# A change to a kernel

A Trainium2 kernel in raw Bass. Each change is traced through the code before it is run; then its result is given, and at the end why.

## The inputs

The reference program's inputs, by name, type and shape:

~~~text
L0_attn_hidden_states: float32 [4, 512, 512]
L0_attn_in_proj_w: float32 [2368, 512]
L0_attn_conv_w: float32 [1280, 1, 4]
L0_attn_conv_b: float32 [1280]
L0_attn_dt_bias: float32 [64]
L0_attn_A_log: float32 [64]
L0_attn_D: float32 [64]
L0_attn_norm_w: float32 [1024]
L0_attn_out_proj_w: float32 [512, 1024]
L0_ffn_SU_ug: float32 [512]
L0_ffn_SU_dp: float32 [2048]
L0_ffn_Wscale_ug: float32 [4096]
L0_ffn_Wscale_dp: float32 [512]
L0_ffn_W_up: float32 [2048, 512]
L0_ffn_W_gate: float32 [2048, 512]
L0_ffn_W_down: float32 [512, 2048]
~~~

## The kernel

This version passes the check below. Parts that the changes do not touch are left out, as marked.

~~~python
from contextlib import ExitStack
import math
import numpy as np
import concourse.bass as bass
from concourse import mybir
F32 = mybir.dt.float32
F32R = mybir.dt.float32r
ALU = mybir.AluOpType
ACT = mybir.ActivationFunctionType
P = 128
BATCH, SEQ, HID = 4, 512, 512
TOK = BATCH * SEQ
NT = TOK // P
KH = HID // P
FF = 2048
CH = 256
NC = FF // CH
# ... lines 18 to 24 left out
NCK = SEQ // P
# ... lines 26 to 28 left out
P_SUG, P_SUD, P_ALOG, P_DTB, P_D, P_CW, P_CB, P_NW, P_WDP, P_END = _c
PASSES = ((0, 0), (0, 1), (1, 0))
def wait(eng, sem, value):
    if isinstance(value, int) and value <= 0:
        return
    eng.wait_ge(sem, value)
# ... lines 35 to 48 left out
def program(nc, x, wug, wsc, wdn, win, wout, cst, par, out):
    ug_s = nc.dram_tensor("ug_split", [NC, P, 2 * KH * 2 * CH], F32, kind="Internal").ap()
    dn_s = nc.dram_tensor("dn_split", [NC, P, 2 * 2 * HID], F32, kind="Internal").ap()
    in_s = nc.dram_tensor("in_split", [NIN + 1, P, 2 * HID], F32, kind="Internal").ap()
    out_s = nc.dram_tensor("out_split", [NB, P, 2 * HID], F32, kind="Internal").ap()
    mid_s = nc.dram_tensor("down_half", [FB, P, HID], F32, kind="Internal").ap()
    cum_m = nc.dram_tensor("cum_move", [NB, 2 * HPB, SEQ], F32, kind="Internal").ap()
    cum_s = nc.dram_tensor("cum_stay", [2, SEQ // 64, HEADS, 64], F32, kind="Internal").ap()
    with ExitStack() as ctx:
        res = ctx.enter_context(nc.sbuf_tensor("res", [P, NT, HID], F32))
        cs = ctx.enter_context(nc.sbuf_tensor("cs", [P, C_END], F32))
        pr = ctx.enter_context(nc.sbuf_tensor("pr", [P, P_WDP], F32))
        sug = ctx.enter_context(nc.sbuf_tensor("sug", [P, KH], F32))
        sud = ctx.enter_context(nc.sbuf_tensor("sud", [P, FB], F32))
        acol = ctx.enter_context(nc.sbuf_tensor("acol", [P, 1], F32))
        i2r = ctx.enter_context(nc.sbuf_tensor("i2r", [P, HEADS], F32R))
        ones = ctx.enter_context(nc.sbuf_tensor("ones", [P, P], F32))
        xn = ctx.enter_context(nc.sbuf_tensor("xn", [P, TPG, HID], F32))
        with nc.sbuf_tensor("raw", [P, 2, KH, 2 * CH], F32) as raw:
            pass
        fxT = ctx.enter_context(nc.sbuf_tensor("fxT", [P, 2, KH, SEQ], F32R))
        with nc.sbuf_tensor("draw", [P, 2, 2, HID], F32) as draw:
            pass
        wi = [ctx.enter_context(nc.sbuf_tensor(f"wi{i}", [P, 2, KH, P], F32R)) for i in range(2)]
        with nc.sbuf_tensor("last", [P, 2, HID], F32) as last:
            pass
        with nc.sbuf_tensor("parts", [P, 3, 2, HID], F32R) as parts:
            pass
        wj = [ctx.enter_context(nc.sbuf_tensor(f"wj{i}", [P, 2, KH, P], F32R)) for i in range(3)]
        xT = ctx.enter_context(nc.sbuf_tensor("xT", [P, 2, KH, SEQ], F32R))
        sc = ctx.enter_context(nc.sbuf_tensor("sc", [P, NC, 4], F32))
# ... lines 80 to 83 left out
        banks = [ctx.enter_context(nc.psum_tensor(f"bank{i}", [P, 512], F32)) for i in range(8)]
        s = dict(res=res, cs=cs, pr=pr, sug=sug, sud=sud, acol=acol, i2r=i2r, ones=ones, xn=xn, banks=banks, raw=raw, draw=draw,
# ... lines 86 to 88 left out
def rsqrt(eng, ch, y, v, t, scale=1.0):
    I32 = mybir.dt.int32
    ch.step(eng.tensor_scalar(v, v, scale, EPS, ALU.mult, ALU.add))
# ... lines 92 to 94 left out
    ch.step(eng.tensor_scalar(y.bitcast(I32), y.bitcast(I32), -1.0, float(0x5F3759DF), ALU.mult, ALU.add))
    for i in range(4):
# ... lines 97 to 100 left out
        ch.step(eng.scalar_tensor_tensor(y, t, 1.5, y, ALU.add, ALU.mult))
# ... lines 102 to 111 left out
def roots(dve, st, mv, ch):
    ch.sync()
    mean, var, d, rstd = (mv[:, i, :] for i in range(4))
    ch.done(dve.tensor_tensor(mean, st[:, :, 1], st[:, :, 4], ALU.add))
    ch.done(dve.tensor_tensor(var, st[:, :, 2], st[:, :, 5], ALU.add))
# ... lines 117 to 119 left out
    ch.step(dve.scalar_tensor_tensor(var, var, 1.0 / HID, d, ALU.mult, ALU.add))
    yield from rsqrt(dve, ch, rstd, var, d)
def begin(nc, s, x, wug, wsc, wdn, win, wout, cst, par, ug_s, dn_s, in_s, out_s, mid_s):
    res, cs, pr, banks, xn, sug, sud, raw, draw, last, parts, fxT, wi, wj, sc = (
        s[n] for n in "res cs pr banks xn sug sud raw draw last parts fxT wi wj sc".split())
# ... lines 125 to 143 left out
    with ExitStack() as ctx:
        def sb(name, shape, dt=F32):
            return ctx.enter_context(nc.sbuf_tensor(f"b_{name}", shape, dt))
        def sem(name):
            return ctx.enter_context(nc.semaphore(f"b_{name}"))
        xT = [s["xT"], sb("xT1", [P, 2, KH, SEQ], F32R)]
# ... lines 150 to 152 left out
        sil, hf = sb("sil", [P, 2, SEQ]), sb("hf", [P, 2, SEQ])
        hb = sb("hb", [P, 2, 2, 2, SEQ], F32R)
# ... lines 155 to 160 left out
        s_par, s_c, s_ex, s_x0, s_x1, s_x, s_sc = (sem(n) for n in "par c ex x0 x1 x sc".split())
# ... lines 162 to 169 left out
        H, I = cs[:, C_H:C_H + P], cs[:, C_I4:C_I4 + P]
# ... lines 171 to 187 left out
        def untransformed(key):
            kind, c, k = key
            return (raw if kind == "ug" else draw)[:, c % 2, k, :]
# ... lines 191 to 214 left out
        def _(sp):
            def fetch(c):
# ... lines 217 to 220 left out
                sp.dma_start(raw[:, c % 2].rearrange("p k n -> p (k n)"), wug[c]).then_inc(s_fr[c % 2], 16)
# ... lines 222 to 237 left out
            def keep_block(m):
                _, dst, at = mixer_block(m)
                low_done(sp, m)
                sp.dma_start(dst[at], msp[:, m % 2].rearrange("p h n -> p (h n)").bitcast(F32)).then_inc(s_ms[m % 2], 16)
# ... lines 242 to 254 left out
            sp.dma_start(pr[:], par[:, 0:P_WDP]).then_inc(s_par, 16)
# ... lines 256 to 314 left out
        def _(pool):
            def butterflies(c, second):
                r = raw[:, c % 2]
                if not second:
                    pool.wait_ge(s_fr[c % 2], 16 * (c // 2 + 1))
                    wait(pool, s_fb, 4 * (c - 1))
                    for n, op in enumerate((ALU.add, ALU.subtract)):
                        pool.tensor_tensor(t1[:, n::2, :], r[:, 0::2, :], r[:, 1::2, :], op).then_inc(s_fb, 1)
                else:
                    pool.wait_ge(s_fb, 4 * (c - 1) + 2)
                    for n, op in enumerate((ALU.add, ALU.subtract)):
# ... lines 326 to 355 left out
        def _(pe):
# ... lines 357 to 366 left out
            def turn(key, after=0):
# ... lines 368 to 379 left out
                to = turn_bank(key)
                if kind == "x":
                    pe.wait_ge(s_row, TPG * c + k + 1)
                    for n in range(KH):
                        ins = pe.transpose(to[:, ck(n)], xn[:, k, ck(n)], I)
                elif key in halves:
                    n, slot, _ = halves[key]
                    pe.wait_ge(s_pl, n + 1)
                    for h in range(2):
                        ins = pe.matmul(to[:], Hr[:], parts[:, slot, h, :], start=(h == 0), stop=(h == 1))
                elif kind == "ug":
                    pe.wait_ge(*((s_fb, 4 * c) if c else (s_b0, 4)))
                    ins = pe.matmul(to[:], H, raw[:, c % 2, k, :], start=True, stop=True)
                else:
                    pe.wait_ge(s_dr[c % 2], 16 * (c // 2 + 1))
                    ins = pe.matmul(to[:], H, draw[:, c % 2, k, :], start=True, stop=True)
# ... lines 396 to 472 left out
        def _(act):
# ... lines 474 to 476 left out
            def turn(key):
                kind, c, k = key
                act.wait_ge(s_tm, turns[key] + 1)
                frm = turn_bank(key)[:]
                if kind == "x":
                    ins = act.copy(turned[c][:, 0, :, ck(k)], frm.rearrange("p (k n) -> p k n", k=KH))
                elif kind == "ug":
                    if k == 0:
                        wait(act, s_us, 16 * (c - 1))
                    ins = act.activation(wu[c % 2][:, 0, k, :], frm, ACT.Copy, scale=sug[:, k:k + 1])
                else:
                    if k == 0:
                        wait(act, s_ds, 16 * (c - 1))
                    ins = act.activation(wd[c % 2][:, 0, k, :], frm, ACT.Copy, scale=sud[:, 2 * c + k:2 * c + k + 1])
                ins.then_inc(s_th, 1)
            def rows(c, ts=range(TPG)):
# ... lines 493 to 495 left out
                for t in ts:
                    at = TPG * (0, 1, 1, 0)[c] + t
                    act.activation(xn[:, t, :], res[:, TPG * (0, 1, 2, 0)[c] + t, :], ACT.Identity,
                                   bias=mv[:, 1, at:at + 1], scale=mv[:, 3, at:at + 1]).then_inc(s_row, 1)
            def silu(n, j):
                act.wait_ge(s_u, 4 * n + j + 1)
                wait(act, s_h, 2 * n - 1 + j)
                act.activation(sil[:, j, :], U[j][:], ACT.Silu, scale=sc[:, n // 2, j:j + 1]).then_inc(s_sil, 1)
            def hidden_high(n, j):
                act.wait_ge(s_h, 2 * n + j + 1)
                wait(act, s_d, TPG * (n - 1))
                act.copy(hb[:, n % 2, 0, j, :], hf[:, j, :]).then_inc(s_hi, 1)
            def high_block(m):
                _, dst, at = mixer_block(m)
                act.wait_ge(s_mr[m % 2], 16 * (m // 2 + 1))
                wait(act, s_ms[m % 2], 16 * (m // 2))
                act.activation(msp[:, m % 2, 0, :], mraw[:, m % 2, :], ACT.Copy,
                               scale=1.0 if dst is in_s else pr[:, P_NW + at:P_NW + at + 1]).then_inc(s_mhi, 1)
# ... lines 514 to 525 left out
            act.activation(s["acol"][:], pr[:, P_ALOG:P_ALOG + 1], ACT.Exp).then_inc(s_ex, 1)
# ... lines 527 to 546 left out
            for n in range(UNITS - 1):
                keys = unit_turns(n)
                silu(n, 0)
# ... lines 550 to 554 left out
                silu(n, 1)
# ... lines 556 to 563 left out
                for j in range(2):
                    hidden_high(n, j)
# ... lines 566 to 570 left out
            silu(UNITS - 1, 0)
            silu(UNITS - 1, 1)
            high_blocks(UNITS - 1)
            rows(3, (0, 1))
            hidden_high(UNITS - 1, 0)
            rows(3, (2, 3))
            hidden_high(UNITS - 1, 1)
# ... lines 578 to 580 left out
        def _(dve):
# ... lines 582 to 589 left out
            def turn(key):
                kind, c, k = key
                dve.wait_ge(s_th, turns[key] + 1)
                frm = turn_bank(key)[:]
                if kind == "x":
                    ins = dve.tensor_tensor(turned[c][:, 1, :, ck(k)], frm.rearrange("p (k n) -> p k n", k=KH),
                                            turned[c][:, 0, :, ck(k)].bitcast(F32), ALU.subtract)
                elif kind == "ug":
                    to = wu[c % 2]
                    ins = dve.scalar_tensor_tensor(to[:, 1, k, :], frm, sug[:, k:k + 1], to[:, 0, k, :].bitcast(F32),
                                                   ALU.mult, ALU.subtract)
                else:
                    to = wd[c % 2]
                    ins = dve.scalar_tensor_tensor(to[:, 1, k, :], frm, sud[:, 2 * c + k:2 * c + k + 1], to[:, 0, k, :].bitcast(F32),
# ... lines 604 to 611 left out
            def hidden(n, j):
                dve.wait_ge(s_sil, 2 * n + j + 1)
                dve.wait_ge(s_u, 4 * n + j + 3)
                wait(dve, s_hi, 2 * n - 1 + j)
                wait(dve, s_lo, 2 * n - 1 + j)
                dve.scalar_tensor_tensor(hf[:, j, :], U[2 + j][:], sc[:, n // 2, 2 + j:3 + j], sil[:, j, :],
                                         ALU.mult, ALU.mult).then_inc(s_h, 1)
            def hidden_low(n, j):
                dve.wait_ge(s_hi, 2 * n + j + 1)
                dve.tensor_tensor(hb[:, n % 2, 1, j, :], hf[:, j, :], hb[:, n % 2, 0, j, :].bitcast(F32),
                                  ALU.subtract).then_inc(s_lo, 1)
            def add(n, ts=range(TPG)):
                for t in ts:
                    dve.wait_ge(s_d, TPG * n + t + 1)
                    r = res[:, TPG * (n % 2) + t, :]
                    dve.tensor_tensor(r, down_bank(n, t)[:], r, ALU.add).then_inc(s_acc, 1)
            def low_block(m):
                if m > NIN:
# ... lines 630 to 632 left out
                    dve.scalar_tensor_tensor(msp[:, m % 2, 1, :], mraw[:, m % 2, :], pr[:, nw:nw + 1],
# ... lines 634 to 636 left out
            dve.tensor_reduce(eight[:], I.rearrange("p (a i) -> p i a", i=PQ), mybir.AxisListType.X, ALU.add).then_inc(s_c, 1)
            dve.tensor_scalar(sug[:], pr[:, P_SUG:P_SUG + KH], 1.0 / math.sqrt(HID), None, ALU.mult).then_inc(s_c, 1)
            dve.tensor_scalar(sud[:], pr[:, P_SUD:P_SUD + FB], 0.5 / math.sqrt(FF), None, ALU.mult).then_inc(s_c, 1)
# ... lines 640 to 648 left out
            for n, op in enumerate((ALU.add, ALU.subtract)):
                dve.tensor_tensor(t1[:, n::2, :], raw[:, 0, 0::2, :], raw[:, 0, 1::2, :], op).then_inc(s_b0, 1)
            dve.wait_ge(s_b0, 2)
            for n, op in enumerate((ALU.add, ALU.subtract)):
                dve.tensor_tensor(raw[:, 0, 2 * n:2 * n + 2, :], t1[:, 0:2, :], t1[:, 2:4, :], op).then_inc(s_b0, 1)
# ... lines 654 to 671 left out
            for n in range(UNITS - 1):
# ... lines 673 to 686 left out
                hidden(n, 0)
# ... lines 688 to 690 left out
                hidden(n, 1)
                hidden_low(n, 0)
                hidden_low(n, 1)
                for key in keys[3]:
                    turn(key)
                if n:
                    add(n - 1)
# ... lines 698 to 707 left out
            for t in range(TPG):
                add(n - 1, (t,))
# ... lines 710 to 713 left out
            hidden(n, 0)
            low_blocks(n)
            hidden(n, 1)
            hidden_low(n, 0)
            hidden_low(n, 1)
            turn(("x", 3, 0))
            turn(("x", 3, 1))
            add(n, (0, 1))
            turn(("x", 3, 2))
            turn(("x", 3, 3))
            add(n, (2, 3))
def mixer(nc, s, ug_s, dn_s, wsc, in_s, out_s, cum_m, cum_s, out):
    res, cs, pr, banks, ones, acol, i2r, xn, xT, fxT, win, wj, sc = (
        s[n] for n in "res cs pr banks ones acol i2r xn xT fxT wi wj sc".split())
    s_g, s_wi, s_wj, s_in = s["gate"], s["wi_full"], s["wj_full"], s["projected"]
    LCONV = 2 + NB
    LGATE = 1 + NB
    QL = 64
    NK = SEQ // QL
    NS = NK - 1
    NPC = SEQ // P
# ... lines 735 to 739 left out
    ITEMS = BATCH + 2
    order = [BI_DT, BI_B, BI_C] + [i for b in range(NB) for i in (NB + b, b)]
    with ExitStack() as ctx:
        def sb(name, shape, dt=F32):
            return ctx.enter_context(nc.sbuf_tensor(f"m_{name}", shape, dt))
        def sem(name):
            return ctx.enter_context(nc.semaphore(f"ms_{name}"))
# ... lines 747 to 749 left out
        hf, hb = xn[:, 2:4, :], sb("hb", [P, 2, 2, SEQ], F32R)
        cv = sb("cv", [P, SEQ])
        xc, zs = sb("xc", [P, 2, SEQ]), sb("zs", [P, 2, SEQ])
        GT, Cf = sb("GT", [P, SEQ]), sb("Cf", [P, SEQ])
        Bf = GT
        du, aS = sb("du", [P, SEQ]), sb("aS", [P, SEQ], F32R)
# ... lines 756 to 760 left out
        L = sb("L", [P, 2, 4, SEQ])
        dw, dl, de, dtf = (L[:, 0, i, :] for i in range(4))
        mvg, stn = sb("mvg", [P, SEQ], F32R), sb("stn", [P, QUADS, P], F32R)
        xd, sta = sb("xd", [P, NPC, P]), sb("sta", [P, NS, P])
        ex, y = sb("ex", [P, SEQ]), sb("y", [P, 2, SEQ])
        low = y[:, 0, 0:P]
        yh = sb("yh", [P, 4, 2, SEQ], F32R)
        acc, ss = sb("acc", [P, TPG, HID]), sb("ss", [P, SEQ])
        rr = sb("rr", [P, 3 * TPG])
        i2x = sb("i2x", [P, 2, P], F32R)
        (s_xn, s_tr, s_xhi, s_xlo, s_pev, s_rw, s_cv, s_xcv, s_e, s_ln, s_cu, s_ah, s_ce, s_xe, s_w,
         s_nu, s_dw, s_dt, s_as, s_dg, s_G, s_B, s_D, s_gt, s_bt, s_dd, s_X, s_xp, s_A, s_L,
         s_xd, s_mv, s_mp, s_Y, s_S, s_st, s_O, s_E, s_ex, s_y, s_z, s_yf, s_ss, s_yh, s_yl, s_V, s_v,
         s_op, s_oa, s_fin, s_own, s_po, s_z0, s_c0, s_sq, s_kp, s_ix, s_ld, s_wo, s_wd, s_out) = (sem(n) for n in (
             "xn tr xhi xlo pev rw cv xcv e ln cu ah ce xe w nu dw dt as dg G B D gt bt dd X xp A L "
             "xd mv mp Y S st O E ex y z yf ss yh yl V v op oa fin own po z0 c0 sq kp ix ld wo wd out").split())
# ... lines 777 to 779 left out
        PB, A, Y, X, S, F = banks[0], banks[1], banks[2], banks[3], banks[4:6], banks[6:8]
        O = S[0]
        I = cs[:, C_I4:C_I4 + P]
# ... lines 783 to 787 left out
            return slice(k * QL, (k + 1) * QL)
        def half(e):
            return slice(HALF * e, HALF * (e + 1))
        def beside_bank(i, t):
            return (S[0], S[1], A if i < BATCH else Y, X)[t]
        def turned(i):
            return xT if i == BATCH else fxT
        def before_item(i):
            return TPG * (i - 1 if i < BATCH else i - 2)
        def opens(at):
            return at % NC == 0 and at < NC * BATCH
        def closes(at):
            return at % NC == NC - 1 and at < NC * BATCH - 1
        def beside_tile(i, t):
            return xn[:, t % 2, :] if i < ITEMS - 1 else L[:, 0, t, :]
        def end_bank(t):
            return (PB, A, X, Y)[t]
# ... lines 805 to 811 stand in the diff
        def kind_of(n):
            return (0, 2, 1, 3)[n % 4]
        def up_slot(n):
            k = n - 4 * NC * BATCH
            if k < 0:
                return wj[n % 3], s_wj[n % 3], 16 * (n // 3 + 1)
            i = k % 5
            loads = k // 5 + 1 + (NIN * BATCH // 2 if i > 2 else len(range((n - k + i) % 3, n - k, 3)))
            return ((wj + win)[(n - k + i) % 3 if i < 3 else i], (s_wj + s_wi)[(n - k + i) % 3 if i < 3 else i], 16 * loads)
        def last_pair(q, b):
            pair = NPAIR * q + (b - 3) // 2
            return pair if b % 2 and 0 <= pair < NPAIR * BATCH else -1
        block = ctx.enter_context(nc.Block())
        @block.sync
        def _(sp):
            def load_in(m):
                wait(sp, s_in, m - 1)
                sp.dma_start(win[m % 2][:].rearrange("p h k n -> p (h k n)").bitcast(F32), in_s[order[m % NIN]]).then_inc(s_wi[m % 2], 16)
            def load_up(n):
# ... lines 831 to 837 left out
                to, loaded, _ = up_slot(n)
                first = kind_of(n) * P
                src = ug_s[n // 4 % NC].rearrange("p (k n) -> p k n", n=2 * CH)[:, :, first:first + P]
                sp.dma_start(to[:].rearrange("p h k m -> p (h k) m").bitcast(F32), src).then_inc(loaded, 16)
# ... lines 842 to 873 left out
            for q in range(ITEMS):
# ... lines 875 to 915 left out
                if q >= 2:
                    g = beside(q)
                    for t in range(TPG):
                        sp.wait_ge(s_acc, TPG * (NC * (q + 1) - 1) + t + 1)
                        sp.dma_start(out[g * SEQ + t * P:g * SEQ + (t + 1) * P], res[:, TPG * g + t, :]).then_inc(s_out, 16)
            sp.wait_ge(s_out, 16 * TPG * BATCH)
        @block.tensor
        def _(pe):
            def in_proj(q, n, half=None):
                m = NIN * q + n
                w = win[m % 2]
                to = bank_of(q, n)
                if half == 1:
                    in_part(to, w, (2, 3)).then_inc(s_in, 1)
                    return
                pe.wait_ge(s_wi[m % 2], 16 * (m // 2 + 1))
                wait(pe, s_xlo, TPG * q)
                if q == 0 and n < 4:
                    pass
                elif n == 0:
                    pe.wait_ge(s_pev, LGATE * q)
                elif n == 1 or q == 0 and n == 4:
                    pe.wait_ge(s_pev, LGATE * q + 1)
                elif n < 5:
                    pe.wait_ge(s_cv, LCONV * q + n - 1)
                elif n % 2:
                    pe.wait_ge(s_pev, LGATE * q + (n - 1) // 2)
                else:
                    pe.wait_ge(s_cv, LCONV * q + n // 2 + 1)
                if half == 0:
                    in_part(to, w, (0, 1))
                else:
                    in_part(to, w, range(KH)).then_inc(s_in, 1)
            def in_part(to, w, ks):
                for k in ks:
                    for i, (a, b) in enumerate(PASSES):
                        ins = pe.matmul(to[:], w[:, a, k, :], xT[:, b, k, :], start=(k == 0 and i == 0), stop=(k == KH - 1 and i == 2))
                return ins
            def turn_tile(q, i):
# ... lines 955 to 959 left out
                for k in range(KH):
                    ins = pe.transpose(PB[:, ck(k)], xn[:, i % 2, ck(k)], I)
# ... lines 962 to 978 left out
            def half_up(n, to, ks=range(KH)):
                w, loaded, count = up_slot(n)
                item = n // (4 * NC)
                frm = turned(item)
# ... lines 983 to 988 left out
                for k in ks:
                    for i, (a, b) in enumerate(PASSES):
                        ins = pe.matmul(to[:], w[:, a, k, :], frm[:, b, k, :], start=(k == 0 and i == 0), stop=(k == KH - 1 and i == 2))
# ... lines 992 to 1057 left out
            def decay(q, b, j):
# ... lines 1059 to 1062 left out
                pe.matmul(A[:], stn[:, j, :], mvg[:], start=True, stop=True).then_inc(s_A, 1)
            def x_rows(q, b):
                pe.wait_ge(s_xcv, LCONV * q + 2 + b + 1)
# ... lines 1066 to 1069 left out
                for i in range(NPC):
                    ins = pe.transpose(X[:, ck(i)], xc[:, b % 2, ck(i)], I)
                ins.then_inc(s_X, 1)
            def ydiag(q, b):
# ... lines 1074 to 1078 left out
                for k in range(NK):
                    for j in range(QUADS):
                        ins = pe.matmul(Y[32 * j:32 * j + 32, cq(k)], xp[:, k, 32 * j:32 * j + 32], L[:, b % 2, j, cq(k)],
                                        start=True, stop=True)
                ins.then_inc(s_Y, 1)
            def new_states(q, b):
                pe.wait_ge(s_xd, NB * q + b + 1)
                if b == 0:
                    pe.wait_ge(s_bt, q + 1)
                    wait(pe, s_fxlo, TPG * q)
                else:
                    pe.wait_ge(s_z, NB * q + b)
                    if b == 1:
                        wait(pe, s_v, q)
                for k in range(NS):
                    i, at = k // 2, half(k % 2)
                    ins = pe.matmul(S[k % 2][:, ck(i)], Bt[at, i, :], xd[at, i, :], start=True, stop=True)
                ins.then_inc(s_S, 1)
            def times_start(q, b):
                pe.wait_ge(s_ix, NB * q + b + 1)
                pe.wait_ge(s_xd, NB * q + b + 1)
                pe.matmul(X[:], i2x[:, b % 2, :], aS[:], start=True, stop=True).then_inc(s_E, 1)
            def from_states(q, b):
                pe.wait_ge(s_st, NB * q + b + 1)
                for k in range(1, NK):
                    ins = pe.matmul(O[:, cq(k)], sta[:, k - 1, :], Cf[:, cq(k)], start=True, stop=True)
                ins.then_inc(s_O, 1)
            def products(q):
                pe.wait_ge(s_xcv, LCONV * q + 2)
                wait(pe, s_fxlo, TPG * q)
                for k in range(NK):
                    for e in range(2):
# ... lines 1111 to 1123 stand in the diff
                          start=True, stop=True).then_inc(s_dgx, 1)
            def turn_d(q):
                pe.wait_ge(s_w, q + 1)
                wait(pe, s_y, NB * q)
                for i, rows in enumerate((dtf, de)):
                    for k in range(NPC):
                        at = HEADS * (NPC * i + k)
                        ins = pe.transpose(Y[:, at:at + HEADS], rows[0:HEADS, ck(k)], cs[0:HEADS, C_I4:C_I4 + HEADS])
                ins.then_inc(s_D, 1)
            in_proj(0, 1)
            up0(0)
# ... lines 1135 to 1145 stand in the diff
            for q in range(BATCH):
                more = q < BATCH - 1
                for b in range(NB):
                    at = NC * q + b
                    end = b == NB - 1
                    pair = last_pair(q, b)
                    x_rows(q, b)
                    decay(q, b, 0)
# ... lines 1154 to 1163 stand in the diff
                        in_proj(q, 5, 1)
                        decay(q, b, 2)
                        new_states(q, b)
                        decay(q, b, 3)
                        up0(at)
                    else:
                        down(at - 1, 0, last_pair(q, b - 1) + 1)
                        if end:
                            turn_tile(q + 1, 0)
                        down(at - 1, 1)
                        decay(q, b, 1)
                        down(at - 1, 2)
                        if end:
                            turn_tile(q + 1, 1)
                        decay(q, b, 2)
                        down(at - 1, 3)
# ... lines 1180 to 1184 left out
                        if not end:
                            in_proj(q, 5 + 2 * b)
                    if b:
                        new_states(q, b)
# ... lines 1189 to 1193 left out
                    if end and more:
                        in_proj(q + 1, 0)
# ... lines 1196 to 1201 left out
                    if not end:
                        in_proj(q, 6 + 2 * b)
                    elif more:
                        in_proj(q + 1, 1)
# ... lines 1206 to 1214 left out
                in_proj(q + 1, 2)
# ... lines 1216 to 1223 left out
                in_proj(q + 1, 3)
                products(q + 1)
                turn_b(q + 1)
                gate0(at + 1, 0)
                ends_out(q + 1)
                in_proj(q + 1, 4)
# ... lines 1230 to 1236 left out
                    sums(q - 1)
                down(at - 1, 2)
                down(at - 1, 3)
                up0(at)
                gate1(at)
                if q == BATCH and b == 6:
                    for t in range(TPG):
                        beside_turn(q + 1, t)
                up1(at)
                if pair >= 0:
                    out_proj(pair, at)
                if at < NC * ITEMS - 1:
                    gate0(at + 1, pair + 1)
            down_last(NC * ITEMS - 1)
        @block.scalar
        def _(act):
# ... lines 1253 to 1265 stand in the diff
                conv_silu(q, 0, Bf[:])
            def c_silu(q):
                wait(act, s_O, NB * q)
                conv_silu(q, 1, Cf[:])
            def x_silu(q, b):
                wait(act, s_X, NB * q + b - 1)
                wait(act, s_y, NB * q + b - 1)
                conv_silu(q, 2 + b, xc[:, b % 2, :])
            def gate(q, b):
                act.wait_ge(s_in, NIN * q + 5 + 2 * b)
                wait(act, s_yf, NB * q + b - 1)
                act.activation(zs[:, b % 2, :], PB[:], ACT.Silu).then_inc(s_pev, 1)
            def turn_tile(q, i):
                act.wait_ge(s_tr, TPG * (q - 1) + i + 1)
                act.wait_ge(s_in, NIN * q)
                act.copy(xT[:, 0, :, ck(i)], PB[:].rearrange("p (k n) -> p k n", k=KH)).then_inc(s_xhi, 1)
# ... lines 1282 to 1285 left out
            def silu(at, j):
                act.wait_ge(s_g, 2 * at + j + 1)
                wait(act, s_lo, 2 * at - 1 + j)
                act.activation(hf[:, j, :], F[1][:], ACT.Silu, scale=sc[:, at % NC, j:j + 1]).then_inc(s_sil, 1)
            def hidden_high(at, j):
                act.wait_ge(s_h, 2 * at + j + 1)
                wait(act, s_d, TPG * at)
                act.copy(hb[:, 0, j, :], hf[:, j, :]).then_inc(s_hi, 1)
            def decay_exp(q, b, j):
# ... lines 1295 to 1299 left out
                act.activation(L[:, b % 2, j, :], A[:], ACT.Exp).then_inc(s_L, 1)
            def times(q, b):
                act.wait_ge(s_E, NB * q + b + 1)
                wait(act, s_yf, NB * q + b)
                act.activation(ex[:], X[:], ACT.Exp).then_inc(s_ex, 1)
# ... lines 1305 to 1316 left out
            def step_in(q):
# ... lines 1318 to 1321 left out
                act.activation(du[:], PB[:], ACT.Identity, bias=pr[:, P_DTB:P_DTB + 1]).then_inc(s_pev, 1)
# ... lines 1323 to 1328 left out
            def step_inverse(q):
                act.wait_ge(s_ln, q + 1)
                act.activation(dtf, dl, ACT.Exp, scale=-1.0).then_inc(s_iw, 1)
            def row(q, i):
# ... lines 1333 to 1337 left out
                act.activation(xn[:, i % 2, :], tiles(q)[i], ACT.Identity, bias=mv[:, 0, 1, i:i + 1],
                               scale=mv[:, 0, 3, i:i + 1]).then_inc(s_xn, 1)
            def beside_row(i, t):
# ... lines 1341 to 1347 left out
                act.activation(beside_tile(i, t), tiles(i + BATCH)[t], ACT.Identity, bias=mv[:, 1, 1, t:t + 1],
                               scale=mv[:, 1, 3, t:t + 1]).then_inc(s_fxn, 1)
            def sums_high(q):
                act.wait_ge(s_cu, q + 1)
                wait(act, s_E, NB * q)
                act.activation(aS[:], du[:], ACT.Copy, scale=acol[:, 0:1]).then_inc(s_ah, 1)
            def to_end(q):
                act.wait_ge(s_ce, q + 1)
                act.activation(de[0:HEADS, :], de[0:HEADS, :], ACT.Exp, scale=acol[0:HEADS, 0:1]).then_inc(s_xe, 1)
            def b_rows(q):
                act.wait_ge(s_B, q + 1)
                wait(act, s_S, NB * q)
                act.copy(Bt[:].rearrange("p c n -> p (c n)"), S[0][:]).then_inc(s_bt, 1)
            def end_decays(q):
                act.wait_ge(s_dgx, q + 1)
                wait(act, s_st, NB * q)
                act.activation(dc[:], A[:, 0:(NS - 1) * HEADS], ACT.Exp).then_inc(s_dc, 1)
            silu(0, 0)
            step_in(0)
            step_exp(0)
            raw(0, 0, NB)
            step_ln(0)
# ... lines 1370 to 1384 stand in the diff
                    at = NC * q + b
                    end = b == NB - 1
# ... lines 1387 to 1394 stand in the diff
                                row(q + 1, j + 2)
                    if older:
                        high(*older)
                    if not end:
                        raw(q, 3 + b, b + 1)
                    times(q, b)
                    if at:
                        hidden_high(at, 0)
                    if end and more:
                        step_in(q + 1)
                    if older:
                        square(*older)
                    if end and more:
                        step_exp(q + 1)
                        raw(q + 1, 0, NB)
                    if at:
                        silu(at, 1)
                    if not end:
                        x_silu(q, b + 1)
# ... lines 1414 to 1420 stand in the diff
                        row(q + 1, 0)
                        row(q + 1, 1)
                if not more:
                    continue
                beside_row(q + 1, 0)
                beside_row(q + 1, 1)
                step_ln(q + 1)
                step_inverse(q + 1)
                raw(q + 1, 1, NB + 1)
                beside_turn(q + 1, 0)
                beside_row(q + 1, 2)
                beside_turn(q + 1, 1)
                beside_row(q + 1, 3)
                c_silu(q + 1)
                beside_turn(q + 1, 2)
                beside_turn(q + 1, 3)
                sums_high(q + 1)
                to_end(q + 1)
                raw(q + 1, 2, 0)
                b_rows(q + 1)
                end_decays(q + 1)
                x_silu(q + 1, 0)
                silu(NC * (q + 1), 0)
                gate(q + 1, 0)
            for at in range(NC * BATCH, NC * ITEMS):
# ... lines 1446 to 1448 left out
                hidden_high(at, 0)
                if at == NC * BATCH:
                    square(q - 1, NB - 1)
                silu(at, 1)
# ... lines 1453 to 1455 left out
                hidden_high(at, 1)
                if at < NC * ITEMS - 1:
                    silu(at + 1, 0)
# ... lines 1459 to 1462 left out
        def _(dve):
# ... lines 1464 to 1469 left out
            def turn_tile(q, i):
                dve.wait_ge(s_xhi, TPG * (q - 1) + i + 1)
                dve.tensor_tensor(xT[:, 1, :, ck(i)], PB[:].rearrange("p (k n) -> p k n", k=KH),
                                  xT[:, 0, :, ck(i)].bitcast(F32), ALU.subtract).then_inc(s_xlo, 1)
            def beside_turn(i, t):
                dve.wait_ge(s_fxhi, before_item(i) + t + 1)
                to = fxT
                dve.tensor_tensor(to[:, 1, :, ck(t)], beside_bank(i, t)[:].rearrange("p (k n) -> p k n", k=KH),
                                  to[:, 0, :, ck(t)].bitcast(F32), ALU.subtract).then_inc(s_fxlo, 1)
            def hidden(at, j):
                dve.wait_ge(s_sil, 2 * at + j + 1)
                dve.wait_ge(s_u, 2 * at + j + 1)
                dve.scalar_tensor_tensor(hf[:, j, :], F[0][:], sc[:, at % NC, 2 + j:3 + j], hf[:, j, :],
                                         ALU.mult, ALU.mult).then_inc(s_h, 1)
            def hidden_low(at, j):
                dve.wait_ge(s_hi, 2 * at + j + 1)
                dve.tensor_tensor(hb[:, 1, j, :], hf[:, j, :], hb[:, 0, j, :].bitcast(F32), ALU.subtract).then_inc(s_lo, 1)
            def add_down(at, t):
                r = res[:, TPG * beside(at // NC) + t, :]
                dve.wait_ge(s_d, TPG * at + t + 1)
                frm = end_bank(t) if at == NC * ITEMS - 1 else F[t % 2]
                dve.tensor_tensor(r, frm[:], r, ALU.add).then_inc(s_acc, 1)
            def add_out(pair, t):
                dve.wait_ge(s_op, TPG * pair + t + 1)
                if pair % NPAIR:
                    dve.tensor_tensor(acc[:, t, :], F[1 - t % 2][:], acc[:, t, :], ALU.add).then_inc(s_oa, 1)
                else:
                    dve.tensor_copy(acc[:, t, :], F[1 - t % 2][:]).then_inc(s_oa, 1)
            def conv(q, n, col):
# ... lines 1499 to 1507 stand in the diff
            def scaled(q, b):
                dve.wait_ge(s_X, NB * q + b + 1)
                wait(dve, s_Y, NB * q + b)
                by = dd[:, 0, :, HPB * b:HPB * (b + 1)].rearrange("p k (j e) -> p k j e", e=2)
                for e in range(2):
                    for i in range(2):
                        at = half(i)
                        ins = dve.tensor_tensor(xp[half(e), i:NK:2, :].rearrange("p k (j e d) -> p k j e d", j=QUADS, e=2)[:, :, :, e, :],
                                                X[at, :].rearrange("p (k j e d) -> p k j e d", k=NPC, j=QUADS, e=2)[:, :, :, e, :],
                                                by[at, :, :, e].unsqueeze(3).to_broadcast([HALF, NPC, QUADS, HDIM]), ALU.mult)
                ins.then_inc(s_xp, 1)
            def scaled_end(q, b):
                wait(dve, s_S, NB * q + b)
                by = dd[:, 1, :, HPB * b:HPB * (b + 1)]
                dve.tensor_tensor(xd[:].rearrange("p k (h d) -> p k h d", h=HPB),
                                  X[:].rearrange("p (k h d) -> p k h d", k=NPC, h=HPB),
                                  by.unsqueeze(3).to_broadcast([P, NPC, HPB, HDIM]), ALU.mult).then_inc(s_xd, 1)
            def times_g(q, b, j):
                dve.wait_ge(s_L, QUADS * (NB * q + b) + j + 1)
                to = L[:, b % 2, j, :]
                ins = dve.tensor_tensor(to, to, GT[:], ALU.mult)
                if j == 2:
                    ins.then_inc(s_mv, 1)
            def states(q, b):
# ... lines 1532 to 1535 left out
                own.step(dve.tensor_copy(sta[:, 0, :], S[0][:, ck(0)]))
                for k in range(1, NS):
# ... lines 1538 to 1541 left out
                    ins = dve.tensor_tensor(sta[:, k, :], S[k % 2][:, ck(k // 2)], sta[:, k, :], ALU.add)
# ... lines 1543 to 1545 left out
            def within(q, b):
# ... lines 1547 to 1552 left out
                dve.scalar_tensor_tensor(y[:, b % 2, :], xc[:, b % 2, :], pr[:, P_D + b:P_D + b + 1], Y[:],
                                         ALU.mult, ALU.add).then_inc(s_y, 1)
            def carried(q, b):
                dve.wait_ge(s_O, NB * q + b + 1)
                dve.wait_ge(s_ex, NB * q + b + 1)
                dve.tensor_tensor(ex[:, QL:SEQ], O[:, QL:SEQ], ex[:, QL:SEQ], ALU.mult).then_inc(s_z, 1)
# ... lines 1559 to 1562 left out
            def step_one(q):
                dve.wait_ge(s_e, q + 1)
                dve.tensor_scalar(dw, de, 1.0, None, ALU.add).then_inc(s_dw, 1)
            def step_rest(q):
                dve.wait_ge(s_dw, q + 1)
                own.step(dve.scalar_tensor_tensor(de, dw, -1.0, de, ALU.add, ALU.subtract))
            def step_out(q):
# ... lines 1570 to 1573 left out
                own.step(dve.scalar_tensor_tensor(dl, du[:], 0.0, dl, ALU.max, ALU.add))
                dve.tensor_scalar(dtf, dl, 100.0, 0.0, ALU.min, ALU.max).then_inc(s_dt, 1)
            def run_sums(q):
                dve.wait_ge(s_dt, q + 1)
                for k in range(NK):
                    ins = dve.tensor_tensor_scan(du[:, cq(k)], ones[:, 0:QL], dtf[:, cq(k)], 0.0, ALU.mult, ALU.add)
# ... lines 1580 to 1587 left out
            def keep_products(q):
                dve.wait_ge(s_G, q + 1)
                dve.wait_ge(s_B, q + 1)
                dve.tensor_copy(GT[:], X[:]).then_inc(s_gt, 1)
            def keep_rows(q):
                dve.wait_ge(s_D, q + 1)
                dve.tensor_copy(dd[:].rearrange("p i k h -> p (i k h)"), Y[:]).then_inc(s_dd, 1)
# ... lines 1595 to 1602 left out
            def ending(q):
                dve.wait_ge(s_oa, TPG * NPAIR * (q + 1))
                for t, tile in enumerate(tiles(q)):
                    dve.scalar_tensor_tensor(tile, acc[:, t, :], rr[:, TPG + t:TPG + t + 1], tile,
                                             ALU.mult, ALU.add).then_inc(s_fin, 1)
            dve.tensor_tensor_scan(low, ones[:], I, 0.0, ALU.mult, ALU.add).then_inc(s_z0, 1)
            dve.memset(mvg[:].bitcast(F32), 0.0).then_inc(s_z0, 1)
            dve.wait_ge(s_z0, 2)
            dve.tensor_scalar(mvg[HALF:P].rearrange("p (n l) -> p n l", l=HALF),
                              low[HALF:P, HALF - 1:P - 1].unsqueeze(1).to_broadcast([HALF, SEQ // HALF, HALF]),
                              NEVER, -NEVER, ALU.mult, ALU.add).then_inc(s_z0, 1)
            dve.scalar_tensor_tensor(mvg[0:ROWS].rearrange("p (k l) -> p k l", k=NK),
                                     unit(2 * HPB, NK).unsqueeze(2).to_broadcast([ROWS, NK, QL]), -1.0,
                                     unit(2 * HPB + NK, NK).unsqueeze(2).to_broadcast([ROWS, NK, QL]),
                                     ALU.mult, ALU.subtract).then_inc(s_z0, 1)
            dve.tensor_scalar(iac[:], cs[0:HEADS, C_I2:C_I2 + HEADS], acol[0:HEADS, 0:1], None, ALU.mult).then_inc(s_z0, 1)
            step_abs(0)
            step_one(0)
            conv(0, 0, NB)
# ... lines 1622 to 1632 stand in the diff
            for q in range(BATCH):
                more = q < BATCH - 1
                other = stats(beside(q + 1), 1) if more else None
                following = stats(q + 1, 0)
                for b in range(NB):
                    at = NC * q + b
                    end = b == NB - 1
                    pair = last_pair(q, b)
                    scaled(q, b)
                    if b:
                        add_down(at - 1, 0)
                    if end:
                        turn_tile(q + 1, 0)
                    scaled_end(q, b)
# ... lines 1647 to 1658 stand in the diff
                        add_down(at - 1, 3)
                    times_g(q, b, 2)
                    if b == 1 and q:
                        keep_sums(q - 1)
                    if end:
                        turn_tile(q + 1, 3)
                    if b == 4 and more:
# ... lines 1666 to 1673 stand in the diff
                    if at:
                        hidden(at, 0)
                        hidden_low(at, 0)
                    if end and more:
                        step_abs(q + 1)
                        step_one(q + 1)
                        step_rest(q + 1)
                    within(q, b)
                    carried(q, b)
                    if end and more:
                        conv(q + 1, 0, NB)
                    if b == 1 and q:
                        norm(q - 1)
                    if b == 2 and q:
                        ending(q - 1)
                    if b in (3, 4) and more:
                        next(other)
                    if b == 4 and more:
                        bias(1, s_fs)
                    if b in (5, 6):
# ... lines 1694 to 1703 stand in the diff
                if not more:
                    continue
                at = NC * q + NB - 1
                step_out(q + 1)
                conv(q + 1, 1, NB + 1)
                add_down(at, 0)
                beside_turn(q + 1, 0)
                add_down(at, 1)
                beside_turn(q + 1, 1)
                add_down(at, 2)
                beside_turn(q + 1, 2)
                run_sums(q + 1)
                beside_turn(q + 1, 3)
                add_down(at, 3)
                sums_low(q + 1)
                ends(q + 1)
# ... lines 1720 to 1723 left out
            for at in range(NC * BATCH, NC * ITEMS):
# ... lines 1725 to 1735 left out
                hidden(at, 0)
                hidden_low(at, 0)
# ... lines 1738 to 1746 left out
                hidden(at, 1)
                if pair >= 0:
                    add_out(pair, 0)
                hidden_low(at, 1)
# ... lines 1751 to 1756 left out
        def _(pool):
# ... lines 1758 to 1760 left out
            pool.tensor_tensor(stn[0:ROWS].rearrange("p j (e s) -> p (j e) s", e=2),
                               unit(0, HPB).unsqueeze(2).to_broadcast([ROWS, HPB, QL]),
                               unit(HPB, HPB).unsqueeze(2).to_broadcast([ROWS, HPB, QL]), ALU.add).then_inc(s_c0, 1)
# ... lines 1764 to 1768 left out
            def times_g(q, b, j):
# ... lines 1770 to 1772 left out
                to = L[:, b % 2, j, :]
                ins = pool.tensor_tensor(to, to, GT[:], ALU.mult)
# ... lines 1775 to 1780 left out
            def combine(q, b):
# ... lines 1782 to 1784 left out
                own.step(pool.tensor_tensor(y[:, b % 2, QL:SEQ], y[:, b % 2, QL:SEQ], ex[:, QL:SEQ], ALU.add))
# ... lines 1786 to 1790 left out
            def add_squares(q, b):
                pool.wait_ge(s_sq, NB * q + b + 1)
                if b:
                    wait(pool, s_ss, (NB - 1) * q + b - 1)
                    pool.tensor_tensor(ss[:], ss[:], y[:, b % 2, :], ALU.add).then_inc(s_ss, 1)
# ... lines 1796 to 1818 left out
def kernel(**inputs):
    import concourse.bacc as _bacc
    from concourse.bass_utils import run_bass_kernel_spmd as _run
    I = {k.split("_", 1)[1]: np.asarray(v) for k, v in inputs.items()}
# ... lines 1823 to 1855 left out
    return r.results[0]["out"].reshape(BATCH, SEQ, HID)
~~~

## The check

Each version is built for the chip and then run in the instruction-level simulator with its race detector on. The run must end, and the outputs must be finite and agree with the reference within bounds. A version can fail by a data race, a semaphore race, a deadlock, NaN or inf, wrong values, a read of memory that it has not written, or a refusal by the build. The simulator fills memory that was never written with NaN and refuses most reads of bytes that still belong to an earlier tile.

## Change 1, to the kernel above

~~~diff
--- before.py
+++ after.py
@@ -805,7 +805,9 @@
         def beside(q):
             return (q + 2) % BATCH
         def bank_of(q, n):
-            return (PB, Y, A, S[1], PB)[n] if q == 0 and n < 5 else PB
+            return (PB, Y, X, S[1], PB)[n] if q == 0 and n < 5 else PB
+        def conv_tile(q, n):
+            return ex[:] if (q, n) == (0, 2) else cv[:]
         def tiles(q):
             q = q if q < BATCH else beside(q)
             return [res[:, TPG * q + i, :] for i in range(TPG)]
@@ -1111,13 +1113,13 @@
                         ins = pe.matmul(X[half(e), cq(k)], Bf[:, cq(k)], Cf[:, cq(k)], start=True, stop=True)
                 ins.then_inc(s_G, 1)
             def turn_b(q):
+                pe.wait_ge(s_xcv, LCONV * q + 1)
                 wait(pe, s_fxlo, TPG * (q - 1) + 3)
                 for i in range(NPC):
                     ins = pe.transpose(S[0][:, ck(i)], Bf[:, ck(i)], I)
                 ins.then_inc(s_B, 1)
             def ends_out(q):
                 pe.wait_ge(s_dg, q + 1)
-                pe.wait_ge(s_cv, LCONV * q + 2)
                 wait(pe, s_fxlo, TPG * (q - 1) + 3)
                 wait(pe, s_L, QUADS * NB * q)
                 pe.matmul(A[:, 0:(NS - 1) * HEADS], ones[0:HEADS, :], dg[:].rearrange("p k h -> p (k h)"),
@@ -1135,11 +1137,12 @@
             in_proj(0, 2)
             gate1(0)
             in_proj(0, 3)
-            in_proj(0, 4)
+            in_proj(0, 4, 0)
+            ends_out(0)
+            in_proj(0, 4, 1)
+            turn_b(0)
             up1(0)
             products(0)
-            turn_b(0)
-            ends_out(0)
             turn_d(0)
             pe.wait_ge(s_c0, 3)
             pe.wait_ge(s_z0, 4)
@@ -1154,10 +1157,10 @@
                     if at == 0:
                         in_proj(q, 5, 0)
                         decay(q, b, 1)
+                        in_proj(q, 5, 1)
                         decay(q, b, 2)
-                        in_proj(q, 5, 1)
+                        new_states(q, b)
                         decay(q, b, 3)
-                        new_states(q, b)
                     elif b == 0:
                         in_proj(q, 5, 0)
                         decay(q, b, 1)
@@ -1253,13 +1256,14 @@
             def raw(q, n, col):
                 at = (1, 2)[n] if n < 2 else 3 + 2 * (n - 2)
                 act.wait_ge(s_in, NIN * q + at + 1)
-                wait(act, s_xcv, LCONV * q + n)
+                if (q, n) != (0, 2):
+                    wait(act, s_xcv, LCONV * q + n)
                 w = P_CW + 4 * col
-                act.activation(cv[:], bank_of(q, at)[:], ACT.Identity, scale=pr[:, w + 3:w + 4],
+                act.activation(conv_tile(q, n), bank_of(q, at)[:], ACT.Identity, scale=pr[:, w + 3:w + 4],
                                bias=pr[:, P_CB + col:P_CB + col + 1]).then_inc(s_rw, 1)
             def conv_silu(q, n, dst):
                 act.wait_ge(s_cv, LCONV * q + n + 1)
-                act.activation(dst, cv[:], ACT.Silu).then_inc(s_xcv, 1)
+                act.activation(dst, conv_tile(q, n), ACT.Silu).then_inc(s_xcv, 1)
             def b_silu(q):
                 wait(act, s_mv, NB * q)
                 wait(act, s_mp, NB * q)
@@ -1370,15 +1374,17 @@
             step_inverse(0)
             b_silu(0)
             raw(0, 1, NB + 1)
+            silu(0, 1)
             sums_high(0)
+            raw(0, 2, 0)
             to_end(0)
+            end_decays(0)
             c_silu(0)
-            raw(0, 2, 0)
             b_rows(0)
             gate(0, 0)
             x_silu(0, 0)
-            silu(0, 1)
-            end_decays(0)
+            hidden_high(0, 0)
+            hidden_high(0, 1)
             for q in range(BATCH):
                 more = q < BATCH - 1
                 for b in range(NB):
@@ -1387,8 +1393,6 @@
                     older = (q, b - 1) if b else (q - 1, NB - 1) if q else None
                     for j in range(QUADS):
                         decay_exp(q, b, j)
-                        if at == 0 and j == 2:
-                            hidden_high(at, 0)
                         if end:
                             turn_tile(q + 1, j)
                             if j < 2:
@@ -1414,7 +1418,8 @@
                         gate(q, b + 1)
                     elif more:
                         b_silu(q + 1)
-                    hidden_high(at, 1)
+                    if at:
+                        hidden_high(at, 1)
                     if not end or not more:
                         silu(at + 1, 0)
                     if b == NB - 2:
@@ -1499,9 +1504,10 @@
                 dve.wait_ge(s_rw, LCONV * q + n + 1)
                 w = P_CW + 4 * col
                 frm = bank_of(q, (1, 2)[n] if n < 2 else 3 + 2 * (n - 2))
+                to = conv_tile(q, n)
                 for d in (1, 2, 3):
-                    ins = dve.scalar_tensor_tensor(cv[:, d:SEQ], frm[:, 0:SEQ - d], pr[:, w + 3 - d:w + 4 - d],
-                                                   cv[:, d:SEQ], ALU.mult, ALU.add)
+                    ins = dve.scalar_tensor_tensor(to[:, d:SEQ], frm[:, 0:SEQ - d], pr[:, w + 3 - d:w + 4 - d],
+                                                   to[:, d:SEQ], ALU.mult, ALU.add)
                     if d < 3:
                         own.step(ins)
                 ins.then_inc(s_cv, 1)
@@ -1622,11 +1628,12 @@
             step_rest(0)
             step_out(0)
             run_sums(0)
+            hidden(0, 0)
             sums_low(0)
             conv(0, 1, NB + 1)
-            hidden(0, 0)
             ends(0)
             conv(0, 2, 0)
+            hidden(0, 1)
             keep_products(0)
             keep_rows(0)
             dve.wait_ge(s_c0, 4)
@@ -1647,12 +1654,16 @@
                     if b:
                         add_down(at - 1, 1)
                     times_g(q, b, 0)
+                    if at == 0:
+                        hidden_low(at, 0)
                     if end:
                         turn_tile(q + 1, 1)
                     if b:
                         add_down(at - 1, 2)
                     if not end:
                         times_g(q, b, 1)
+                    if at == 0:
+                        hidden_low(at, 1)
                     if end:
                         turn_tile(q + 1, 2)
                     if b:
@@ -1666,8 +1677,6 @@
                         next(other)
                     if b == 6:
                         next(following)
-                    if at == 0:
-                        hidden_low(at, 0)
                     states(q, b)
                     if not end:
                         conv(q, 3 + b, b + 1)
@@ -1694,10 +1703,12 @@
                         next(following)
                     if b == 6:
                         bias(0, s_ms)
-                    hidden(at, 1)
+                    if at:
+                        hidden(at, 1)
                     if pair >= 0:
                         add_out(pair, 0)
-                    hidden_low(at, 1)
+                    if at:
+                        hidden_low(at, 1)
                     if pair >= 0:
                         for t in range(1, TPG):
                             add_out(pair, t)
~~~

### Trace

1. Hunks in order.
- `bank_of(0, 2)` moves from `A` to `X`. `conv_tile` returns `ex` for (0, 2), else `cv`.
- `turn_b` gains a wait on `s_xcv`. `ends_out` loses its `s_cv` wait.
- PE prologue: `in_proj(0, 4)` is split in halves around `ends_out(0)`, and `turn_b(0)` now precedes `up1(0)` and `products(0)`.
- PE first item: `in_proj(0, 5, 1)` and `new_states` move one decay earlier.
- ACT `raw` skips one `s_xcv` wait, and `raw` and `conv_silu` use `conv_tile`.
- ACT prologue: `silu(0, 1)`, `raw(0, 2, 0)`, `end_decays(0)` and both `hidden_high(0, *)` move. The loop copies are removed or guarded.
- DVE: `conv` uses `conv_tile`. `hidden(0, 0)`, `hidden(0, 1)`, `hidden_low(0, 0)` and `hidden_low(0, 1)` move, with guards `if at`.

2. Bank `X`. `in_proj(0, 2)` writes it with `start=(k == 0 and i == 0)` and raises `s_in` to 3. `raw(0, 1, NB + 1)` has at = 2, waits `s_in` >= 3 and reads `X`. `conv(0, 1)` waits `s_rw` >= 2 and reads `X`. Can `products(0)` overwrite `X` too early? It waits `s_xcv` >= 2. The second increment is `c_silu(0)`, which waited `s_cv` >= 2, the end of `conv(0, 1)`. ACT's raw read precedes that on its FIFO queue. Both readers are finished before the write.

3. Bank `A`. The dropped `s_cv` wait of 2 guarded reads of `A` by the conv of item (0, 2), which is now in `X`. For q > 0, `bank_of` gives `PB`, so that wait did not protect `A`. The remaining kinds of reader include beside tile 2, covered by `s_fxlo` >= 4(q-1)+3, and decay exponentials, covered by `s_L` >= QUADS*NB*q. For q = 0 nothing in this block uses `A` earlier. The write waits `s_dg` >= 1 for `dg`.

4. Does `decay(0, 0, 0)` overwrite `A` before `end_decays(0)` reads it? The opening lines of `decay` are left out. However, `x_rows(0, 0)` comes first on PE and waits `s_xcv` >= 3, which is `x_silu(0, 0)`. ACT now issues `end_decays(0)` before `x_silu(0, 0)`, and the Trainium skill (PSUM page) describes the ScalarE queue as strict FIFO. The new placement strengthens the ordering.

5. Split projection. `in_proj(0, 4, 0)` waits weights `s_wi[0]` >= 48 and `s_pev` >= 1, so `step_in(0)` has read `PB`. It runs k = 0, 1 with the start on the first matmul. `ends_out(0)` starts a group in `A`, another bank. The PSUM page of the Trainium skill limits a `first_mm` clear to the output's 2 KiB bank and written quadrants, so the partial sum in `PB` keeps its bits. Half 1 runs k = 2, 3 and raises `s_in` to 5. Same shape for item 5: the decays between go to `A`.

6. `turn_b(0)` reads `Bf` and writes `S[0]`. The new wait `s_xcv` >= 1 means `b_silu(0)` has written `Bf`. `keep_products` overwrites the alias `GT` only after `s_G` and `s_B`. `b_rows(0)` reads `S[0]` after `s_B`, and `new_states(0, 0)` rewrites it after `s_bt` >= 1. That closes both directions.

7. The tile `ex`. `raw(0, 2, 0)` waits `s_in` >= 4, reads `S[1]`, fills all of `ex` and raises `s_rw` to 3. `conv(0, 2)` waits 3 and updates `ex[:, d:SEQ]` with `own.step` between shifts, raising `s_cv` to 3. `x_silu(0, 0)` waits 3 and reads `ex`. Could the skipped `s_xcv` wait let it hit `cv`, still live for `c_silu(0)`? No, the destination is different. The next `cv` writer, `raw(0, 3, 1)`, waits `s_xcv` >= 3, after both silus. The next `ex` writer is `times(0, 0)`, which waits `s_E` >= 1 from `times_start(0, 0)`, behind the wait of `x_rows(0, 0)` on PE for `s_xcv` >= 3, which is `x_silu(0, 0)`. The shapes of `ex` and `cv` agree, [P, SEQ].

8. Semaphore identities: `s_rw` is raised by ACT only in order 1, 2, 3, and `s_cv` by DVE in order 1, 2, 3. Raising `s_rw` to 3 before `conv(0, 1)` finishes only satisfies its >= 2 more fully, and the second raw was already issued. No increment substitutes for another.

9. `hf` and F banks. `silu(0, 1)` waits `s_g` >= 2, skips `s_lo` (value 0), writes `hf[:, 1]` and raises `s_sil` to 2. `hidden(0, 0)` waits `s_sil` >= 1 and `s_u` >= 1; `hidden(0, 1)` waits 2 and 2. `hidden_high(0, 0)` and `hidden_high(0, 1)` wait `s_h` 1 and 2, raising `s_hi` to 1 and 2. `hidden_low` waits 1 and 2, raising `s_lo` to 1 and 2. Every item-0 call occurs once: the mid-loop calls were already under `if at:`, and the tail ones now are. At at = 1, `silu(1, 0)` waits `s_lo` >= 1 and `silu(1, 1)` waits 2, so `hf` halves are free. `hidden_high(1, 0)` waits `s_d` >= 4 for `hb`.

10. Deadlock in the prologue? DVE runs `run_sums(0)`, then `hidden(0, 0)`, needing `up0(0)` near the front of PE. ACT's `silu(0, 1)` needs `gate1(0)`, which follows `in_proj(0, 2)` and needs bank `F[1]`, released by `silu(0, 0)` at ACT's front. `sums_high(0)` has `s_cu` from `run_sums(0)`. `sums_low(0)` follows. `conv(0, 1)` needs `s_rw` 2, already issued. `ends(0)` follows; `ends_out(0)` waits `s_dg` >= 1, and its result frees `end_decays(0)`; the body of `ends` is left out, but `sums_high` and `to_end` both come before `end_decays` on ACT. `c_silu(0)` needs `s_cv` 2, available.

11. Continuing, PE proceeds to `in_proj(0, 4, 1)`, `turn_b(0)` with `s_xcv` 1 already there, and `up1(0)` with `s_h` 1 there. `hidden(0, 1)` gets `s_u` 2 ahead of `products(0)`, so DVE reaches `keep_products` after it. ACT's `b_rows`, `gate` (`s_in` 5), `x_silu` (`s_cv` 3) and the two highs (`s_h` 2) all have producers ahead. No ring forms in the printed waits.

12. First loop item. PE: `x_rows`, decay 0, half of projection 5 (`s_pev` >= 2 from `gate(0, 0)`), decay 1, second half, decay 2, `new_states`, decay 3. `new_states(0, 0)` waits `s_xd` 1, and DVE issues `scaled_end` before any `times_g`, so decay 3 is not required for it. `S[1]` was read by `raw` and `conv(0, 2)` before `x_silu`, hence before `x_rows`. DVE's two early `hidden_low` calls wait on `s_hi` values raised before ACT's decay loop.

13. Forecast: the riskiest new access is the early `raw(0, 2, 0)` into `ex`. It is closed by `s_rw` 3, `s_cv` 3 and, ahead of `times(0, 0)`, its wait for `s_E`, which comes behind the wait for `s_xcv` 3 on PE. Left-out bodies of `ends`, `decay` and the half-up waits keep some doubt, but the printed lines order every moved access, and a clean run is expected.

Verdict before the run: it passes the check (chance of passing: 82 in 100).

### Result

The version passed the check. It also gave the right result on a Trainium2 chip.

## Why change 1 passed

A near version failed with a data race:

~~~text
RaceCondition: Single-core race (core 0)
READ(m_GT) without proper synchronization with prior op WRITE(m_GT) which is Activation instruction #230, but this READ is only synchronized with Activation instructions through #229.
Prior Instruction I-13004 : ACT Activation wait:S[ms_cv]>=1 out=[dt.float32@m_GT_set:[[512, 128], [1, 512]]] in=[dt.float32@m_cv_set:[[512, 128], [1, 512]], 0, 1, 0] func=ActivationFunctionType.Silu  update:S[ms_xcv]++1
[cut]
~~~

From that version to this one:

~~~diff
--- before.py
+++ after.py
@@ -1114,4 +1114,5 @@
                 ins.then_inc(s_G, 1)
             def turn_b(q):
+                pe.wait_ge(s_xcv, LCONV * q + 1)
                 wait(pe, s_fxlo, TPG * (q - 1) + 3)
                 for i in range(NPC):
~~~

The place most easily broken is `turn_b(0)`. The change issues it before `up1(0)` and `products(0)`. Before, `products(0)` came first on PE with `pe.wait_ge(s_xcv, LCONV * q + 2)`, a wait for 2 at q = 0, so the write of `Bf` by `b_silu(0)` was covered. For q = 0, `wait(pe, s_fxlo, TPG * (q - 1) + 3)` has the value -1 and returns without a wait.

The added `pe.wait_ge(s_xcv, LCONV * q + 1)` waits for 1. ACT raises `s_xcv` in the order of its `conv_silu` calls, so 1 means that `b_silu(0)` has written `Bf`, which is `m_GT` through `Bf = GT`.

The near version differs by that line alone. Its message names I-13004, a Silu from `m_cv` to `m_GT` waiting `ms_cv` >= 1 and raising `ms_xcv`: this is `b_silu(0)`. The reader's instruction is cut off; likely it is a transpose in `turn_b(0)`. The checker counted its ordering only through Activation instruction #229, one short of #230, so the earlier `s_dg` wait in `ends_out(0)` did not count as covering the write. The instruction that raises `s_dg` is not printed, so the reason is not shown.

The rule, that a cross-engine read needs a wait reaching its writer, comes from the message and agrees with the architecture page. The near version on a chip: not run.

The trace in hindsight. Step 6 decided it: it found that `s_xcv` >= 1 means `Bf` is written, which is exactly what the near version lacked. It did not say that the old cover was `products(0)` standing in front with a wait for 2. Step 13 ranked `raw(0, 2, 0)` into `ex` as riskiest; the run shows the wait in `turn_b` to be indispensable to the checker.

Recounted: `s_wi[0]` 48, `s_pev` 1 and 2, `s_in` 3, 4 and 5, `s_d` 4.

Steps 4, 10 and 11 leaned on left-out bodies (`decay`, `ends`, `gate1`, the up halves). The pass settles for the simulator that no race or deadlock arises there; the chip run gave the right result.

To carry over. When a PE call is moved ahead of another, list the semaphore waits it inherited from the call that stood in front, and check that a wait of its own, or one that still stands in front of it, reaches the cross-engine writer of each operand, with the value worked out for the first trip.
